# A change to a kernel

A Trainium2 kernel in Tile. Each change is traced through the code before it is run; then its result is given, and at the end why.

## The inputs

From the reference program:

~~~python
kernel_name = 'mk_conv_seq_d2_conv_nchw512_da11cf'
def setup_inputs(seed: int = 0):
    np.random.seed(seed)
    _w = jnp.asarray
    def _rec_inputs():
        import jax
        import jax.numpy as jnp
        _gk = jax.random.key(seed)
        x = -0.0002928 + 1 * jax.random.normal(jax.random.fold_in(_gk, 1), (8, 512, 32, 32), jnp.float32)
        return x
    x = _rec_inputs()
    def _L0_conv_setup():
        import jax, jax.numpy as jnp
        import numpy as np
        import math
        C = 512
        NUM_HEADS = 8
        HEAD_DIM = C // NUM_HEADS
        GROUPS = 8
        EPS = 1e-05
        key = jax.random.key(seed)
        ks = jax.random.split(key, 7)
        B, H, W = (8, 32, 32)
        x = jax.random.normal(ks[0], (B, C, H, W), dtype=jnp.float32)
        gn_scale = jax.random.normal(ks[1], (C,), dtype=jnp.float32) * 0.02 + 1.0
        gn_bias = jax.random.normal(ks[2], (C,), dtype=jnp.float32) * 0.02
        qkv_w = jax.random.normal(ks[3], (3 * C, C), dtype=jnp.float32) / math.sqrt(C)
        qkv_b = jax.random.normal(ks[4], (3 * C,), dtype=jnp.float32) * 0.02
        proj_w = jax.random.normal(ks[5], (C, C), dtype=jnp.float32) / math.sqrt(C)
        proj_b = jax.random.normal(ks[6], (C,), dtype=jnp.float32) * 0.02
        return {'x': x, 'gn_scale': gn_scale, 'gn_bias': gn_bias, 'qkv_w': qkv_w, 'qkv_b': qkv_b, 'proj_w': proj_w, 'proj_b': proj_b}
    _L0_conv_all = _L0_conv_setup()
    _L0_conv_in = {k: v for k, v in _L0_conv_all.items() if k in ('gn_scale', 'gn_bias', 'qkv_w', 'qkv_b', 'proj_w', 'proj_b', )}
    del _L0_conv_all
    def _L1_conv_setup():
        import jax, jax.numpy as jnp
        import numpy as np
        NUM_HEADS = 8
        NUM_GROUPS = 32
        EPS = 1e-05
        key = jax.random.key(seed)
        ks = jax.random.split(key, 7)
        B, C, H, W = (8, 512, 32, 32)
        x = jax.random.normal(ks[0], (B, C, H, W), dtype=jnp.float32)
        gn_w = jnp.ones((C,), dtype=jnp.float32)
        gn_b = jnp.zeros((C,), dtype=jnp.float32)
        qkv_w = jax.random.normal(ks[1], (3 * C, C), dtype=jnp.float32) * (1.0 / np.sqrt(C))
        qkv_b = jnp.zeros((3 * C,), dtype=jnp.float32)
        proj_w = jax.random.normal(ks[2], (C, C), dtype=jnp.float32) * (1.0 / np.sqrt(C))
        proj_b = jnp.zeros((C,), dtype=jnp.float32)
        return {'x': x, 'gn_w': gn_w, 'gn_b': gn_b, 'qkv_w': qkv_w, 'qkv_b': qkv_b, 'proj_w': proj_w, 'proj_b': proj_b}
    _L1_conv_all = _L1_conv_setup()
    _L1_conv_in = {k: v for k, v in _L1_conv_all.items() if k in ('gn_w', 'gn_b', 'qkv_w', 'qkv_b', 'proj_w', 'proj_b', )}
    del _L1_conv_all
    return {
        "x": x,
        "L0_conv_gn_scale": _L0_conv_in["gn_scale"],
        "L0_conv_gn_bias": _L0_conv_in["gn_bias"],
        "L0_conv_qkv_w": _L0_conv_in["qkv_w"],
        "L0_conv_qkv_b": _L0_conv_in["qkv_b"],
        "L0_conv_proj_w": _L0_conv_in["proj_w"],
        "L0_conv_proj_b": _L0_conv_in["proj_b"],
        "L1_conv_gn_w": _L1_conv_in["gn_w"],
        "L1_conv_gn_b": _L1_conv_in["gn_b"],
        "L1_conv_qkv_w": _L1_conv_in["qkv_w"],
        "L1_conv_qkv_b": _L1_conv_in["qkv_b"],
        "L1_conv_proj_w": _L1_conv_in["proj_w"],
        "L1_conv_proj_b": _L1_conv_in["proj_b"],
    }
~~~

## The kernel

This version passes the check below. Parts that the changes do not touch are left out, as marked.

~~~python
import math
from collections import deque
from contextlib import ExitStack
from functools import partial
import concourse.bass as bass
import concourse.tile as tile
from concourse import mybir
from concourse.bass import ts
from concourse.masks import make_identity
F32 = mybir.dt.float32
I32 = mybir.dt.int32
AF = mybir.ActivationFunctionType
ALU = mybir.AluOpType
AX = mybir.AxisListType
DEP = mybir.DependencyInfo(mybir.DependencyClass.Sync, mybir.DependencyReason.DATA)
P = 128
HEADS = 8
EPS = 1e-5
GROUPS = (8, 32)
GAMMA, BETA, QB, KB, VB, PB = range(6)
SUM_MIN, SUM_MAX = 2.0**-20, 2.0**60
def name_of(i):
    return getattr(i, "ins", i).name
def fast_path(ctx, tc, x, qkv_wT, proj_wT, vecs, groups, out, flag):
    nc = tc.nc
    B, C, N = x.shape
    CC = C // P
    D = C // HEADS
    NT = N // P
    FD = 512
    NH = N // FD
    H = P // 2
    FD2 = FD // 2
    BL = 32
    SCALE = 1.0 / math.sqrt(D)
    INNER = {"q": (2, 5, 4, 3), "k": (1, 2, 7, 5, 4, 3), "o": (2, 3, 4)}
    assert D == H and C == FD
    def pool(name, bufs, **kw):
        return ctx.enter_context(tc.tile_pool(name=name, bufs=bufs, **kw))
    const = pool("const", 1)
    wpool = pool("wpool", 1)
    xnpool = pool("xnpool", 1)
    aopool = pool("aopool", 1)
# ... lines 44 to 46 left out
    accpool = pool("accpool", 2)
    tpool = pool("tpool", 1)
    tmppool = pool("tmppool", 1)
    trpool = pool("trpool", 2)
    rbpool = pool("rbpool", 1)
    small = pool("small", 2)
# ... lines 53 to 55 left out
    sbank = [ps.tile([P, 2, FD], F32, tag=f"s{i}", name=f"s{i}") for i in range(2)]
    apair = [ps.tile([P, 2, FD], F32, tag=f"a{i}", name=f"a{i}") for i in range(2)]
    abank = [apair[i // 2][:, i % 2, :] for i in range(4)]
    turns = [t[:, i, :] for i in range(2) for t in (*sbank, *apair)]
    vec = const.tile([P, 2, 6, CC], F32, name="vec")
    gmat = const.tile([P, 2, P], F32, name="gmat")
    ones = const.tile([P, H], F32, name="ones")
    half = const.tile([P, CC], F32, name="half")
    okay = const.tile([P, 2 * BL], F32, name="okay")
    asum = const.tile([P, 2 * B * CC], F32, name="asum")
    inner_left = [
        {
            sel: mids.tile([P, len(ks), 3, P], F32, tag=f"il{sel}{l}", name=f"il{sel}{l}")
# ... lines 69 to 72 left out
    mid = [mids.tile([C, N], F32, tag=f"mid{b}", name=f"mid{b}") for b in range(B)]
    units = [(l, b) for l in range(2) for b in range(B)]
    def gate(*insts):
        n = nc.tensor.nop(nofuse=True)
        n = getattr(n, "ins", n)
        for i in insts:
            tc.add_manual_dep(n, name_of(i), DEP, reason="tiles of the PE run independently")
    def load_x(u, tiles, first=0):
        l, b = units[u]
        src = x[b] if l == 0 else mid[b]
        for c, t in enumerate(tiles, first):
            nc.sync.dma_start(t, src[c * P : (c + 1) * P, :])
    def load_xn(u):
        t = xnpool.tile([P, CC, N], F32, tag="xn", name=f"xn_{u}")
        load_x(u, [t[:, c, :] for c in range(CC)])
        return t
    def load_res(u):
        tiles = [ppool.tile([P, N], F32, tag="p", name=f"x_{u}_{c}") for c in range(CC)]
        load_x(u, tiles)
        return tiles
    def load_weights(l, which=range(3), after=None):
        mats = []
        src = qkv_wT[l].rearrange("(c p) o -> p c o", p=P)
        for i in which:
            a = wpool.tile([P, CC, C], F32, tag=f"w{i}", name=f"w{i}_{l}")
            n = nc.sync.dma_start(a, src[:, :, i * C : (i + 1) * C])
            if after is not None:
                tc.add_manual_dep(
                    getattr(n, "ins", n), name_of(after), DEP, reason="x comes first"
                )
                after = None
            mats.append(a)
        return mats
    def mix_weights(l, mats, engine, first=0):
        lefts, parts = [], []
        add, sub = engine.tensor_add, engine.tensor_sub
        for i, a in enumerate(mats, first):
            a11, a12 = a[:, :2, :FD2], a[:, 2:, :FD2]
            a21, a22 = a[:, :2, FD2:], a[:, 2:, FD2:]
            s1, s2, s4 = (
                wpool.tile([P, 2, FD2], F32, tag=f"s{k}w{i}", name=f"s{k}w{i}_{l}")
                for k in (1, 2, 4)
            )
            parts += [
                partial(add, s1, a21, a22), partial(sub, s2, s1, a11),
                partial(sub, a21, a11, a21), partial(sub, s4, a12, s2),
            ]
            lefts.append({1: a11, 2: a12, 3: s4, 4: a22, 5: s1, 6: s2, 7: a21})
        return lefts, parts
    def mix_right(name, low, high):
        b11, b12 = low[:, :, :FD], low[:, :, FD:]
        b21, b22 = high[:, :, :FD], high[:, :, FD:]
        factors = {1: b11, 2: b21, 3: b22, 7: b12}
        def part(i):
            if i == 0:
                for k, n in ((5, 1), (6, 2), (4, 4)):
                    factors[k] = tpool.tile([P, 2, FD], F32, tag=f"{name[0]}{n}", name=f"{name}_t{n}")
            t1, t2, t4 = (factors[k] for k in (5, 6, 4))
            nc.vector.tensor_sub(
                *((t1, b12, b11), (t2, b22, t1), (t4, b21, t2), (b12, b22, b12))[i]
            )
        return factors, [partial(part, i) for i in range(4)]
    def mix_inner(b, t, engine):
        b11, b12 = b[:, 0, :FD2], b[:, 0, FD2:]
        b21, b22 = b[:, 1, :FD2], b[:, 1, FD2:]
        t1, t2, t3, t4 = (t[:, i, :] for i in range(4))
        sub = engine.tensor_sub
        return {1: b11, 2: b21, 3: b22, 4: t4, 5: t1, 6: t2, 7: t3}, [
            partial(sub, t1, b12, b11), partial(sub, t2, b22, t1),
            partial(sub, t3, b22, b12), partial(sub, t4, b21, t2),
        ]
    def inner_lefts(k, left, made):
        a11, a12 = left[:, 0, :P], left[:, 1, :P]
        a21, a22 = left[:, 0, P:], left[:, 1, P:]
        s1, s2, s4 = made
        return {1: a11, 2: a12, 3: s4, 4: a22, 5: s1, 6: s2, 7: a21}
    def mix_inner_in(b, t, engine):
        sub = engine.tensor_sub
        b11, b12 = b[:, 0, :FD2], b[:, 0, FD2:]
        b21, b22 = b[:, 1, :FD2], b[:, 1, FD2:]
        t1, t2, t4 = (t[:, i, :] for i in range(3))
        sub(t1, b12, b11)
        sub(t2, b22, t1)
        sub(b12, b22, b12)
        sub(t4, b21, t2)
        return {1: b11, 2: b21, 3: b22, 4: t4, 5: t1, 6: t2, 7: b12}
    def mix_inner_left(l, lefts):
        sub = nc.gpsimd.tensor_sub
        def part(sel, n, k, room, after=None):
            left = lefts[sel][k]
            s1, s2, s4 = (room[:, j * P : (j + 1) * P] for j in range(3))
            a11, a12 = left[:, 0, :P], left[:, 1, :P]
            a21, a22 = left[:, 0, P:], left[:, 1, P:]
            first = nc.gpsimd.tensor_add(s1, a21, a22)
            first = getattr(first, "ins", first)
            if after is not None:
                tc.add_manual_dep(first, name_of(after), DEP, reason="spread over attention")
            sub(s2, s1, a11)
            sub(a21, a11, a21)
            sub(s4, a12, s2)
            nc.sync.dma_start(inner_left[l][sel][:, n], room.rearrange("p (s o) -> p s o", s=3))
        return [partial(part, sel, n, k) for sel in lefts for n, k in enumerate(INNER[sel])]
    def left_rooms(name, pool, tag, cols):
        t = pool.tile([P, cols], F32, tag=tag, name=name)
        return [t[:, i : i + 3 * P] for i in range(0, cols - 3 * P + 1, 3 * P)]
    def load_inner_left(u):
        l, _ = units[u]
        flat = vpool.tile([P, NT, C], F32, tag="v", name=f"il_{u}").rearrange("p t o -> p (t o)")
        made, end = {}, 0
        for sel in "qk":
            ks = INNER[sel]
            first, end = end, end + len(ks) * 3 * P
            part = flat[:, first:end].rearrange("p (k s o) -> p k s o", s=3, o=P)
            nc.sync.dma_start(part, inner_left[l][sel])
            made[sel] = {k: [part[:, j, i, :] for i in range(3)] for j, k in enumerate(ks)}
        return made
    def load_proj(l, tag):
        w = wpool.tile([P, CC, C], F32, tag=tag, name=f"wproj_{l}_{tag}")
        nc.sync.dma_start(w, proj_wT[l].rearrange("(c p) o -> p c o", p=P))
        return w
    def norm_parts(u, xs, lo=0, hi=CC):
        l, _ = units[u]
        st = {}
        n = hi - lo
        def work(name):
            return small.tile([P, CC], F32, tag=name, name=f"{name}_{u}_{lo}")[:, :n]
        def stats(c, h):
            if c == lo and h == 0:
                st["stats"] = small.tile([P, CC, NH, 6], F32, tag="stats", name=f"stats_{u}_{lo}")
                st["mv"] = small.tile([P, CC, 2], F32, tag="mv", name=f"mv_{u}_{lo}")[:, :n, :]
            st["last"] = nc.vector.bn_stats(st["stats"][:, c - lo, h, :], xs[:, c, ts(h, FD)])
        def aggregate():
            for c in range(n):
                st["last"] = nc.vector.bn_aggr(
                    st["mv"][:, c, :], st["stats"][:, c, :, :].rearrange("p h s -> p (h s)")
                )
        def grouped(bank, rhs, *after):
            gate(*after)
            for r in range(2):
                rows = slice(r * H, (r + 1) * H)
                nc.tensor.matmul(
                    bank[rows, :n], gmat[rows, l, rows], rhs[rows], start=True, stop=True
                )
        def means(bank, *after):
            grouped(bank, st["mv"][:, :, 0], st["last"], *after)
            mean = st["mean"] = work("mean")
            nc.vector.tensor_copy(mean, bank[:, :n])
            d = work("d")
            nc.vector.tensor_sub(d, st["mv"][:, :, 0], mean)
            d2 = work("d2")
            nc.vector.tensor_mul(d2, d, d)
            e = st["e"] = work("e")
            st["last"] = nc.vector.tensor_add(e, d2, st["mv"][:, :, 1])
        def variances(bank, *after):
            grouped(bank, st["e"], st["last"], *after)
            var = st["var"] = work("var")
            st["last"] = nc.vector.tensor_scalar_add(var, bank[:, :n], EPS)
            y = st["y"] = work("y")
            nc.gpsimd.tensor_tensor(y, var, half[:, :n], ALU.pow)
        def scales():
            y, var = st["y"], st["var"]
# ... lines 234 to 241 left out
            st["scale"] = work("scale")
            nc.vector.tensor_mul(st["scale"], rstd, vec[:, l, GAMMA, lo:hi])
            ms = work("ms")
            nc.vector.tensor_mul(ms, st["mean"], st["scale"])
            st["shift"] = work("shift")
            nc.vector.tensor_sub(st["shift"], vec[:, l, BETA, lo:hi], ms)
        def apply(c, h):
            cols = xs[:, c, ts(h, FD)]
            nc.scalar.activation(
                cols, cols, AF.Identity,
                bias=st["shift"][:, c - lo : c - lo + 1], scale=st["scale"][:, c - lo : c - lo + 1],
            )
        def apply_now(c, h):
            cols = xs[:, c, ts(h, FD)]
            nc.vector.tensor_scalar(
                cols, cols, st["scale"][:, c - lo : c - lo + 1], st["shift"][:, c - lo : c - lo + 1],
                ALU.mult, ALU.add,
            )
        return st, stats, aggregate, means, variances, scales, apply, apply_now
    def norm_first(xs, weights, mixing):
        bank = sbank[1][:, 0, :]
        (
            (first, stats_1, aggregate_1, means_1, variances_1, scales_1, apply_1, apply_now_1),
            (second, stats_2, aggregate_2, means_2, variances_2, scales_2, apply_2, apply_now_2),
        ) = (norm_parts(0, xs, lo, lo + 2) for lo in (0, 2))
        def idle_products(n, of=gmat.rearrange("p l m -> p (l m)")):
            for _ in range(n):
                nc.tensor.matmul(
                    sbank[0][:, 0, : 2 * P], of[:, :P], of[:, : 2 * P], start=True, stop=True
                )
        idle_products(3, xs[:, 0, :])
        for h in range(NH):
            stats_1(0, h)
        mixing_w = weights(first["last"])
        for h in range(NH):
            stats_1(1, h)
        aggregate_1()
        stats_2(2, 0)
        means_1(bank)
        idle_products(3)
        stats_2(2, 1)
        variances_1(bank)
        idle_products(4)
        for h in range(NH):
            stats_2(3, h)
        aggregate_2()
        scales_1()
        apply_now_1(0, 0)
        apply_1(1, 0)
        apply_now_1(0, 1)
        apply_1(1, 1)
        means_2(bank, first["last"])
        idle_products(3)
        mixing_w[0]()
        def rest():
            variances_2(bank)
            mixing[0]()
            scales_2()
            for h in (1, 0):
                apply_now_2(2, h)
                apply_2(3, h)
            mixing[1]()
            mixing_w[1]()
        return rest, mixing_w
    class Unit:
# ... lines 307 to 322 left out
    def blocks(name, left, right, tokens, c11, others, done, u3_in, summed, inner={}, rests=None,
               u2_in=(trpool, "tr"), between=None, behind=None, p1=None):
        bx, by, bz = apair[0], sbank[0], apair[1]
        sums, taken = [], []
        def products(bank, k, start, stop, between=None):
            block_product(bank, left[k], right[k], tokens, start, stop, between)
        def inner_products(bank, k, first=False):
            if k not in inner:
                products(bank, k, first, k != 5)
# ... lines 332 to 340 left out
            }
            def step(j):
                nc.tensor.matmul(
                    dst[j], a[j], b[j], start=j in (1, 5) or first and j in (2, 4),
                    stop=j not in (1, 6), skip_group_check=True,
                )
                if j in to:
                    taken.append(nc.scalar.copy(to[j], dst[j]))
# ... lines 349 to 351 left out
        def fold(rest):
            add = nc.gpsimd.tensor_add
            add(rest[:, 0, FD2:], rest[:, 0, FD2:], rest[:, 1, FD2:])
            add(rest[:, 1, FD2:], rest[:, 1, :FD2], rest[:, 1, FD2:])
        def add_rest(r, h, rest, alone=None):
            if rest is not None:
                fold(rest)
                rests(r, h, rest, alone)
        def work(pool, tag, k):
            sums.append(pool.tile([P, 2, FD], F32, tag=tag, name=f"{k}_{name}"))
            return sums[-1]
# ... lines 363 to 388 left out
        rest = inner_products(bx, 2, fresh)
# ... lines 390 to 404 left out
        rest = inner_products(by, 4)
# ... lines 406 to 410 left out
        rest = inner_products(bz, 3)
# ... lines 412 to 417 left out
    def plain_sum(_, to, bank, more):
        nc.vector.tensor_add(to, bank, more)
    ORDER, ORDER_5, ORDER_1 = (1, 2, 3, 6, 5, 4, 7), (1, 5, 2, 6, 3, 4, 7), (2, 3, 1, 4, 5, 6, 7)
    def room_of(pool, tag):
        return lambda name: pool.tile([P, 2, FD], F32, tag=tag, name=name)
    def inner_of(w, sel, left):
        x, z, s1 = apair[0], apair[1], sbank[1]
# ... lines 425 to 439 left out
    def projections(w, rest, between=None):
        u = w.u
        l, _ = units[u]
        w.last = {"q": [], "k": [], "v": []}
        g = 0
        def done(_):
            nonlocal g
            g += 1
            for part in rest.get(g, ()):
                part()
        early = {"q": {}, "k": {}, "v": {}}
        if between is not None:
            copies = []
            def behind():
                for i, sel, bank, pool, tag in (
                    (1, "k", apair[1], ppool, "p"), (2, "v", sbank[1], rbpool, "rb")
                ):
                    block_product(bank, w.lefts[i][1], w.right[1], sel == "v", True, True)
                    p1 = pool.tile([P, 2, FD], F32, tag=tag, name=f"p1_{sel}_{u}")
                    copies.append(partial(nc.scalar.copy, p1, bank))
                    early[sel]["p1"] = p1
# ... lines 461 to 484 left out
            def summed(r, to, bank, more):
                for i in range(2):
                    pr = 2 * r + i
                    nc.vector.scalar_tensor_tensor(
                        to[:, i, :], bank[:, i, :], vec[:, l, bias, pr : pr + 1], more[:, i, :],
                        ALU.add, ALU.add,
                    )
            def others(r, h, bank, more, part=None):
                for i in range(2):
                    pr = 2 * r + i
                    n = FD if part is None or i == 0 else FD2
                    to, one, two = tiles[pr][:, h * FD : h * FD + n], bank[:, i, :n], more[:, i, :n]
                    w.last[sel].append(
                        nc.vector.tensor_add(to, one, two) if h else
                        nc.vector.scalar_tensor_tensor(
                            to, one, vec[:, l, bias, pr : pr + 1], two, ALU.add, ALU.add
                        )
                    )
            def rests(r, h, rest, alone=None):
                add = nc.gpsimd.tensor_add
                for i in range(2):
                    cols = tiles[2 * r + i][:, ts(h, FD)]
                    if alone is not None and i == 1:
                        add(cols[:, FD2:], alone[:, 1, FD2:], rest[:, 1, FD2:])
                        w.last[sel].append(add(cols[:, :FD2], cols[:, :FD2], rest[:, 1, :FD2]))
                    else:
                        w.last[sel].append(add(cols, cols, rest[:, i, :]))
# ... lines 512 to 518 left out
        def values():
            w.v = vpool.tile([P, NT, C], F32, tag="v", name=f"v_{u}")
            def of_tokens(t):
                return t.rearrange("p a (b o) -> p (a b) o", b=2)
            def v11(bank, more, _):
                to, cols = w.v[:, : NT // 2, :FD2], of_tokens(bank)
                w.last["v"].append(
                    nc.scalar.copy(to, cols) if more is None else
                    nc.vector.tensor_add(to, cols, of_tokens(more))
                )
            def v_others(r, h, bank, more, _=None):
                w.last["v"].append(
                    nc.vector.tensor_add(
                        w.v[:, ts(h, NT // 2), ts(r, FD2)], of_tokens(bank), of_tokens(more)
                    )
                )
# ... lines 535 to 544 left out
        if not w.v_first:
            values()
    def project(w, after):
        l, b = units[w.u]
        dst = mid[b] if l == 0 else out[b]
        g = 0
        def plus(to, o, cols, more):
            return nc.vector.scalar_tensor_tensor(
                to, cols, vec[:, l, PB, o : o + 1], more, ALU.add, ALU.add
            )
        def done(sums):
            nonlocal g
            g += 1
            for i in range(2):
                if g == 2:
                    u2 = sums[1][:, i, :]
                    plus(u2, i, w.res[i][:, FD:], u2)
                elif g == 4:
                    u3 = sums[2][:, i, :]
                    plus(u3, 2 + i, w.res[2 + i][:, FD:], u3)
                elif g == 5:
                    p1 = sums[0][:, i, :]
                    plus(p1, 2 + i, w.res[2 + i][:, :FD], p1)
            after(g)
        results = {}
        def store(o, h):
            nc.sync.dma_start(dst[o * P : (o + 1) * P, ts(h, FD)], results[o, h])
        def c11(bank, *_):
            for i in range(2):
                cols = results[i, 0] = w.res[i][:, :FD]
                plus(cols, i, bank[:, i, :], cols)
        def others(r, h, bank, more, _=None):
            for i in range(2):
                o = 2 * r + i
                results[o, h] = more[:, i, :]
                w.evac[h] = nc.vector.tensor_add(more[:, i, :], bank[:, i, :], more[:, i, :])
                if (r, h) == (1, 1):
                    store(o, h)
        def rests(r, h, rest, _):
            for i in range(2):
                o = 2 * r + i
                cols = results[o, h]
                nc.gpsimd.tensor_add(cols, cols, rest[:, i, :])
                store(o, h)
        w.evac = [None, None]
        x, z, s1 = apair[0], apair[1], sbank[1]
        tmp = room_of(tmppool, "tmp")
        plan = {
            2: (s1, z, ORDER, tmp), 4: (x, s1, ORDER, tmp), 3: (s1, x, ORDER, room_of(accpool, "acc"))
        }
        inner = {k: (*w.inner_o[k], *plan[k]) for k in w.inner_o}
        w.taken = blocks(
            f"o_{w.u}", w.left, w.right_o, False, c11, others, done, (rbpool, "rb"), plain_sum, inner, rests
        )
# ... lines 599 to 601 left out
        def products(g, c):
            o, h = divmod(g, NH)
            nc.tensor.matmul(
                turns[g], w.wproj[:, c, ts(o, P)], w.ao[c // 2][:, c % 2, ts(h, FD)],
                start=(c == 0), stop=(c == CC - 1),
            )
# ... lines 608 to 610 left out
        for part in rest:
# ... lines 612 to 620 left out
    def attention(w, at_step, at_end):
        u = w.u
        w.ao = [
            aopool.tile([P, 2, N], F32, tag=f"ao{i}", name=f"ao_{u}_{i}") for i in range(2)
# ... lines 625 to 627 left out
        state = {"exp": [], "p": [], "free": [[], []], "acc": {}}
        tmps = tmppool.tile([P, 2, FD], F32, tag="tmp", name=f"tmp_{u}")
        def scores(s):
# ... lines 631 to 659 left out
            p = ppool.tile([P, 2, FD], F32, tag="p", name=f"p_{u}_{s}")
# ... lines 661 to 664 left out
        def products(s):
# ... lines 666 to 675 left out
            for r in range(2):
                rows = slice(r * H, (r + 1) * H)
                for j in range(2):
                    lo = pr * P + j * D
                    nc.tensor.matmul(
                        banks[r][j * H : (j + 1) * H, :],
                        w.v[rows, t, lo : lo + D],
                        p[rows, j, :],
                        start=(t == 0),
                        stop=(t == NT - 1),
                    )
        def summed(s, p):
            c, t = divmod(s, NT)
            if t == 0:
                state["first"] = p
                return
            acc = state["acc"].get(c)
            if t == 1:
                acc = accpool.tile([P, 2, FD], F32, tag="acc", name=f"acc_{u}_{c}")
                state["acc"][c] = acc
                nc.vector.tensor_add(acc, state["first"], p)
            else:
                nc.vector.tensor_add(acc, acc, p)
        def evacuate(c):
            pr, qh = divmod(c, NH)
            banks = abank[2 * (c % 2) : 2 * (c % 2) + 2]
            tmp = tmps[:, c % 2, :]
            i0 = nc.scalar.copy(tmp, banks[0])
            i1 = nc.vector.tensor_add(w.ao[pr // 2][:, pr % 2, ts(qh, FD)], banks[1], tmp)
            state["free"][c % 2] = [i0, i1]
        def transposed(c):
            tr = trpool.tile([P, 2, FD], F32, tag="tr", name=f"tr_{u}_{c}")
            nc.vector.transpose(tr, state["acc"].pop(c))
            state["tr"] = tr
        def reduced(c):
            pr, qh = divmod(c, NH)
            if qh == 0:
                state["red"] = small.tile([P, 2, NH, FD // BL], F32, tag="red", name=f"red_{u}_{pr}")
            red = state["red"]
            nc.vector.tensor_reduce(
                red[:, :, qh, :], state["tr"].rearrange("p j (f i) -> p j f i", i=BL), AX.X, ALU.add
            )
            if qh == NH - 1:
                lt = small.tile([BL, P // BL - 1, 2 * BL], F32, tag="lt", name=f"lt_{u}_{pr}")
                for k in range(1, P // BL):
                    nc.sync.dma_start(
                        lt[:, k - 1, :], red[k * BL : (k + 1) * BL].rearrange("i j h f -> i (j h f)")
                    )
                state["lt"] = lt
        def reciprocals(pr):
            def work(name):
                return small.tile([BL, 2 * BL], F32, tag=name, name=f"{name}_{u}_{pr}", bufs=1)
            lt = state["lt"]
            one, two, tot, rows, rec = map(work, ("one", "two", "tot", "rows", "rec"))
            nc.vector.tensor_add(
                one, state["red"][:BL].rearrange("i j h f -> i (j h f)"), lt[:, 0, :]
            )
            nc.vector.tensor_add(two, lt[:, 1, :], lt[:, 2, :])
            nc.vector.tensor_add(tot, one, two)
            nc.vector.transpose(rows, tot)
# ... lines 736 to 739 left out
            drec = dram.tile([2, N], F32, tag="drec", name=f"drec_{u}_{pr}")
            nc.sync.dma_start(
                drec.rearrange("j (p i) -> p j i", i=BL), rec.rearrange("p (j i) -> p j i", i=BL)
            )
            rb = rbpool.tile([P, N], F32, tag="rb", name=f"rb_{u}_{pr}")
            for j in range(2):
                nc.sync.dma_start(
                    rb[j * H : (j + 1) * H, :], drec[j : j + 1, :].to_broadcast([H, N])
                )
            state["rb"] = rb
        def divide(pr):
            col = u * CC + pr
            nc.vector.scalar_tensor_tensor(
                w.ao[pr // 2][:, pr % 2, :], w.ao[pr // 2][:, pr % 2, :], 1.0, state["rb"], ALU.mult, ALU.mult,
                accum_out=asum[:, col : col + 1],
            )
        def add_bias(pr, h):
            cols = w.ao[pr // 2][:, pr % 2, ts(h, FD)]
            nc.scalar.activation(
                cols, cols, AF.Identity, bias=vec[:, units[u][0], VB, pr : pr + 1]
            )
        follow = {s: [s - 1] for s in range(NT, n_steps)}
        follow.update({s: [s - 2] for s in range(2, NT - 1)})
        follow[NT - 1] = [NT - 3, NT - 2]
        follow[n_steps - 2] = []
        follow[n_steps - 1] = [n_steps - 3, n_steps - 2]
        for s in range(n_steps):
            c, t = divmod(s, NT)
            p = scores(s)
            for done in follow.get(s, ()):
                products(done)
            if t == 0 and c > 0:
                evacuate(c - 1)
                transposed(c - 1)
            if t == 2 and c > 0:
                reduced(c - 1)
            if c % NH == 1 and t == 0 and c > 1:
                reciprocals(c // NH - 1)
            if c % NH == 1 and t == 6 and c > 1:
                divide(c // NH - 1)
            if c % NH == 0 and t in (2, 3) and c > 2:
                add_bias(c // NH - 2, t - 2)
            summed(s, p)
            at_step(s, state)
        products(n_steps - 1)
        at_end()
# ... lines 786 to 790 left out
        def bias_last():
            for h in range(NH):
                add_bias(CC - 1, h)
        w.right_o, mixing = mix_right(f"o_{u}", *w.ao)
        parts = {
            3: [lambda: reciprocals(CC - 1)], 10: [lambda: divide(CC - 1)], 14: [bias_last],
            17: mixing[:2], 21: [mixing[3], mixing[2]],
        }
        w.inner_o = {}
        l, _ = units[u]
        src = inner_left[l]["o"].rearrange("p k s o -> p (k s) o")
        lefts = []
        def load_left():
            n = 2 * FD // P
            t = trpool.tile([P, n, P], F32, tag="tr", name=f"lo_{u}")
            nc.sync.dma_start(t, src[:, :n, :])
            lefts.extend(t[:, i, :] for i in range(n))
        def mix_o(k):
            tag = {2: "x2", 3: "x1", 4: "x4"}[k]
            room = tpool.tile([P, 4, FD2], F32, tag=tag, name=f"ro{k}_{u}")
            if k == INNER["o"][-1]:
                w.inner_o[k] = mix_inner_in(w.right_o[k], room, nc.vector)
                lefts.append(room[:, 3, :P])
                nc.sync.dma_start(lefts[-1], src[:, len(lefts) - 1, :])
            else:
                w.inner_o[k], subs = mix_inner(w.right_o[k], room, nc.vector)
                for part in subs:
                    part()
        def finish():
            for i, k in enumerate(INNER["o"]):
                w.inner_o[k] = (inner_lefts(k, w.left[k], lefts[3 * i : 3 * i + 3]), w.inner_o[k])
        parts[15] = [load_left]
        parts[18] = [partial(mix_o, 2)]
        parts[21] += [partial(mix_o, 4), partial(mix_o, 3)]
        w.finish = finish
        return parts
    xn = xnpool.tile([P, CC, N], F32, tag="xn", name="xn_0")
    tiles = [xn[:, c, :] for c in range(CC)]
    load_x(0, tiles[:2])
    nc.sync.dma_start(gmat, groups.rearrange("l p m -> p l m"))
    load_x(0, tiles[2:], 2)
    nc.sync.dma_start(vec, vecs.rearrange("p (l v c) -> p l v c", l=2, v=6))
    nc.vector.memset(ones, 1.0)
    nc.vector.memset(half, -0.5)
    nc.vector.memset(okay, 1.0)
    right, mixing = mix_right("x_0", xn[:, :2], xn[:, 2:])
    lefts, left_o, mixing_o = [], {}, []
    def first_weights(after):
        made, parts = mix_weights(0, load_weights(0, after=after), nc.vector)
        lefts.extend(made)
        (made,), parts_o = mix_weights(0, [load_proj(0, "wproj")], nc.vector, 3)
        left_o.update(made)
        mixing_o.extend(parts_o)
        return parts
    between, mixing_w = norm_first(xn, first_weights, mixing)
    rest = {g: mixing_w[i : i + 2] for i, g in ((2, 1), (8, 3), (10, 5), (4, 8), (6, 10))}
    rest[12] = mixing_o
    old = None
    for u in range(2 * B):
        w = Unit()
        w.u, w.right, w.lefts, w.inner = u, right, lefts, None
        w.evac_before, w.taken_before = [], []
        rest.setdefault(2, []).extend([mixing[3], mixing[2]])
        for sel in "qk":
            tiles = [
                qkpool.tile([P, N], F32, tag=sel, name=f"{sel}_{u}_{pr}") for pr in range(CC)
            ]
            setattr(w, sel, tiles)
        if u > 0:
            w.made, w.inner, parts = old.made_next, {}, {}
            for k in INNER["q"]:
                room = ppool.tile([P, 4, FD2], F32, tag="p", name=f"r{k}_{u}")
                w.inner[k], parts[k] = mix_inner(right[k], room, nc.gpsimd)
            for k, pr in ((1, 3), (7, 2)):
                room = w.k[pr].rearrange("p (a b) -> p a b", a=4)
                w.inner[k], parts[k] = mix_inner(right[k], room, nc.vector)
            for part in parts[2] + parts[5]:
                part()
            for g, k in ((2, 4), (3, 3), (5, 1), (7, 7)):
                rest.setdefault(g, []).extend(parts[k])
        if u == B - 1:
            coming, made_parts = [], []
            def mix_coming(lo, hi):
                for part in coming[1][lo:hi]:
                    part()
            def first_made():
                made_parts.extend(mix_inner_left(1, dict(zip("qk", coming[0]))))
                for room in left_rooms("lt", trpool, "tr", 2 * FD):
                    made_parts.pop(0)(room)
            rest[14].append(lambda: coming.extend(mix_weights(1, load_weights(1, (0, 1)), nc.vector)))
            for g, lo, hi in ((15, 0, 4), (17, 4, 6), (20, 6, 8)):
                rest.setdefault(g, []).append(partial(mix_coming, lo, hi))
            rest[20].append(first_made)
        if u == 0:
            def first_left_part(i, part):
                part(left_rooms(f"l{i}", tpool, ("o1", "o2", "o4")[i % 3], 2 * FD)[0])
            after = [14] * len(INNER["q"]) + [
                14 + {1: 1, 2: 3, 7: 4, 5: 5, 4: 6, 3: 7}[k] for k in INNER["k"]
            ]
            for i, part in enumerate(mix_inner_left(0, dict(zip("qk", lefts)))):
                rest.setdefault(after[i], []).append(partial(first_left_part, i, part))
        projections(w, rest, between)
        between = None
        if old is not None:
            old.res = load_res(old.u)
        nxt = None
        if u + 1 < 2 * B:
            xn = load_xn(u + 1)
            nxt = norm_parts(u + 1, xn)
            right, mixing = mix_right(f"x_{u + 1}", xn[:, :2], xn[:, 2:])
        else:
            again = load_xn(u)
            w.res = [again[:, c, :] for c in range(CC)]
            w.wproj = load_proj(1, "w0")
        left_parts = []
        if u == B - 1:
            lefts = coming[0]
            rooms = left_rooms("lw2", wpool, "w2", CC * C)
            for k in (1, 2, 4):
                rooms += left_rooms(f"ls{k}", wpool, f"s{k}w2", 2 * FD2)
            made_parts = [
                partial(part, rooms[i % len(rooms)]) for i, part in enumerate(made_parts)
            ]
        def stats_of(*which):
            for i in which if nxt is not None else ():
                nxt[1](i // NH, i % NH)
        if old is not None:
            old.left = left_o
            old.finish()
            stats_after = {3: (0, 1, 2), 4: (3,), 6: (4, 5), 7: (6, 7)}
            def after(g):
                stats_of(*stats_after.get(g, ()))
                if u == B - 1:
                    for part in {3: made_parts[:3], 7: made_parts[3:]}.get(g, ()):
                        part()
            project(old, after)
            if u == B - 1:
                left_v, mixing_w = mix_weights(1, load_weights(1, (2,)), nc.vector, 2)
                lefts = lefts + left_v
                left_parts = [
                    lambda _, i=i: [part() for part in mixing_w[i : i + 2]] for i in (0, 2)
                ]
            w.evac_before, w.taken_before = old.evac, old.taken
            if u == B:
                (left_o,), mixing_o = mix_weights(1, [load_proj(1, "wproj")], nc.vector, 3)
                left_parts = [
                    lambda _, i=i: [part() for part in mixing_o[i : i + 2]] for i in (0, 2)
                ]
        if u % B == 0:
            left_parts = left_parts + [
                lambda step, i=i, part=part: part(
                    left_rooms(f"lo{i}_{u}", tpool, f"o{i}", 2 * FD)[0], step
                )
                for i, part in zip(
                    (1, 2, 4), mix_inner_left(units[u][0], {"o": left_o})
                )
            ]
        def at_step(s, state):
            if nxt is None:
                return
            st, stats, aggregate, means, variances, scales, apply, _ = nxt
            c, t = divmod(s, NT)
            if left_parts and t in (3, 7) and s >= 3 * NT - 1:
                left_parts.pop(0)(state["exp"][-1])
            pair = (c + 1) % 2
            free = state["free"][pair]
            late = int(u == 0)
            if late and NT // 2 <= s < 2 * NT and s % 3 != 2:
                stats_of((s - NT // 2) * 2 // 3)
            if c == 1 + late and t == 1:
                aggregate()
            elif c == 1 + late and t == 3:
                means(abank[2 * pair], *free)
                free[:] = [st["last"]]
            elif c == 1 + late and t == 5:
                variances(abank[2 * pair], *free)
                free[:] = [st["last"]]
            elif c == 2 + late and t == 0:
                scales()
            elif late and 3 <= c < 6 and t in (3, 5, 7):
                i = 3 * (c - 3) + (t - 3) // 2
                if i < CC * NH:
                    apply(i // NH, i % NH)
            elif not late and 2 <= c < 2 + CC and t in (4, 6):
                apply(c - 2, int(t == 6))
            elif c == 2 + CC and t in (2, 5):
                mixing[int(t == 5)]()
        def at_end():
            if u + 1 < 2 * B:
                w.made_next = load_inner_left(u + 1)
        rest = attention(w, at_step, at_end)
        old = w
    both = const.tile([P, 1], F32, name="both")
    def verdict():
        fin = small.tile([P, 2 * B * CC], F32, tag="fin", name="fin", bufs=1)
        nc.vector.tensor_scalar(fin, asum, 0.0, 0.0, ALU.mult, ALU.is_equal)
        low = small.tile([P, 2], F32, tag="low", name="low", bufs=1)
        nc.vector.tensor_reduce(low[:, 0:1], fin, AX.X, ALU.min)
        nc.vector.tensor_reduce(low[:, 1:2], okay, AX.X, ALU.min)
        nc.vector.tensor_mul(both, low[:, 0:1], low[:, 1:2])
    project_last(old, [part for g in (3, 10, 14) for part in rest[g]] + [verdict])
    nc.tensor.matmul(turns[0][:1, :1], both, ones[:, :1], start=True, stop=True)
    nc.scalar.copy(flag, turns[0][:1, :1])
def general_path(ctx, tc, x, qkv_wT, proj_wT, vecs, groups, out):
    nc = tc.nc
    B, C, N = x.shape
    CC = C // P
    D = C // HEADS
    NT = N // P
    FD = 512
    NH = N // FD
    QC = 256
    KT = FD // P
    SCALE = 1.0 / math.sqrt(D)
    def pool(name, bufs, **kw):
        return ctx.enter_context(tc.tile_pool(name="g" + name, bufs=bufs, **kw))
# ... lines 1007 to 1009 left out
    aopool = pool("aopool", CC)
    vpool = pool("vpool", NT)
    qkpool = pool("qkpool", 1)
    ppool = pool("ppool", 2)
# ... lines 1014 to 1017 left out
    def bank(name):
        return ps_1.tile([P, FD], F32, tag="bank", name="g" + name)
    vec = const.tile([P, 2, 6, CC], F32, name="gvec")
    nc.sync.dma_start(vec, vecs.rearrange("p (l v c) -> p l v c", l=2, v=6))
    gmat = const.tile([P, 2, P], F32, name="ggmat")
    nc.sync.dma_start(gmat, groups.rearrange("l p m -> p l m"))
    wqkv, wproj = [], []
    for l in range(2):
        w = const.tile([P, CC, 3 * C], F32, name=f"gwqkv_{l}")
        nc.sync.dma_start(w, qkv_wT[l].rearrange("(c p) o -> p c o", p=P))
        wqkv.append(w)
        w = const.tile([P, CC, C], F32, name=f"gwproj_{l}")
        nc.sync.dma_start(w, proj_wT[l].rearrange("(c p) o -> p c o", p=P))
        wproj.append(w)
    ident = const.tile([P, P], F32, name="gident")
    make_identity(nc, ident)
    def group_norm(l, xs):
        def work(name, *shape):
            return small.tile([P, *(shape or (CC,))], F32, tag=name, name=f"g{name}_{l}")
# ... lines 1037 to 1059 left out
        nc.vector.reciprocal(r0, s0)
        s1 = work("s1")
        nc.vector.tensor_mul(s1, var, r0)
        s2 = work("s2")
        nc.vector.tensor_add(s2, s1, s0)
        s3 = work("s3")
        nc.vector.tensor_scalar_mul(s3, s2, 0.5)
        rstd = work("rstd")
        nc.vector.reciprocal(rstd, s3)
# ... lines 1069 to 1075 left out
        for c in range(CC):
            t = xnpool.tile([P, N], F32, tag="xn", name=f"gxn_{l}_{c}")
# ... lines 1078 to 1082 left out
    def layer(l, b, xs):
        xn = group_norm(l, xs)
        vT = []
        for t in range(NT):
# ... lines 1087 to 1092 left out
            v = vpool.tile([P, C], F32, tag="v", name=f"gv_{l}_{t}")
# ... lines 1094 to 1096 left out
        for pr in range(CC):
            q = qkpool.tile([P, N], F32, tag="q", name=f"gq_{l}_{pr}")
            k = qkpool.tile([P, N], F32, tag="k", name=f"gk_{l}_{pr}")
            ao = aopool.tile([P, N], F32, tag="ao", name=f"gao_{l}_{pr}")
# ... lines 1101 to 1119 left out
            for chunk in range(N // QC):
                pav = bank(f"pav_{l}_{pr}_{chunk}")
                for j in range(2):
                    rows = slice(j * D, (j + 1) * D)
                    pts = ptpool.tile([P, NT, QC], F32, tag="pts", name=f"gpts_{l}_{pr}_{chunk}_{j}")
                    for col in range(QC // P):
                        i = chunk * (QC // P) + col
                        name = f"{l}_{pr}_{i}_{j}"
                        s = ps_s.tile([P, N], F32, tag="s", name=f"gs_{name}")
# ... lines 1129 to 1133 left out
                        nmax = small.tile([P, 1], F32, tag="nmax", name=f"gnmax_{name}")
                        nc.vector.tensor_reduce(nmax, s, AX.X, ALU.max, negate=True)
                        p = ppool.tile([P, N], F32, tag="p", name=f"gp_{name}")
                        sums = small.tile([P, 1], F32, tag="sums", name=f"gsums_{name}")
                        nc.scalar.activation(p, s, AF.Exp, bias=nmax, accum_out=sums)
                        rsum = small.tile([P, 1], F32, tag="rsum", name=f"grsum_{name}")
# ... lines 1140 to 1170 left out
    with tc.For_i(0, B, 1) as b:
        xs = []
        for c in range(CC):
            t = xpool.tile([P, N], F32, tag="x", name=f"gx_{c}")
# ... lines 1175 to 1182 left out
def attention_blocks_kernel(tc, x, qkv_wT, proj_wT, vecs, groups, out):
    nc = tc.nc
    with tc.tile_pool(name="flag", bufs=1) as keep:
        flag = keep.tile([1, 1], I32, name="flag")
        with ExitStack() as ctx:
            ctx.enter_context(tc.manual_schedule())
            fast_path(ctx, tc, x, qkv_wT, proj_wT, vecs, groups, out, flag)
        good = nc.values_load(flag[0:1, 0:1], min_val=0, max_val=P)
        with tc.If(good < P, preferred_fallthrough_block=False):
            with ExitStack() as ctx:
                general_path(ctx, tc, x, qkv_wT, proj_wT, vecs, groups, out)
def kernel(**inputs):
# ... lines 1195 to 1198 left out
    B, C, H, W = given["x"].shape
# ... lines 1200 to 1222 left out
    aps = {
        name: nc.dram_tensor(name, a.shape, mybir.dt.from_np(a.dtype), kind="ExternalInput").ap()
        for name, a in arrays.items()
    }
    out = nc.dram_tensor("out_dram", (B, C, H * W), F32, kind="ExternalOutput").ap()
# ... lines 1228 to 1240 left out
~~~

## The check

Each version is built for the chip and then run in the instruction-level simulator with its race detector on. The run must end, and the outputs must be finite and agree with the reference within bounds. A version can fail by a data race, a semaphore race, a deadlock, NaN or inf, wrong values, a read of memory that it has not written, or a refusal by the build. The simulator fills memory that was never written with NaN and refuses most reads of bytes that still belong to an earlier tile. Tile gives a tile its slot at its first write; tiles of one tag take their slots in the order in which the code first writes them, while other ready work may be reordered; a deadlock over slots is found when the kernel is built.

## Change 1, to the kernel above

~~~diff
--- before.py
+++ after.py
@@ -158,19 +158,22 @@
         return {1: b11, 2: b21, 3: b22, 4: t4, 5: t1, 6: t2, 7: b12}
     def mix_inner_left(l, lefts):
         sub = nc.gpsimd.tensor_sub
-        def part(sel, n, k, room, after=None):
+        def part(sel, n, k, room, later=None):
             left = lefts[sel][k]
             s1, s2, s4 = (room[:, j * P : (j + 1) * P] for j in range(3))
             a11, a12 = left[:, 0, :P], left[:, 1, :P]
             a21, a22 = left[:, 0, P:], left[:, 1, P:]
-            first = nc.gpsimd.tensor_add(s1, a21, a22)
-            first = getattr(first, "ins", first)
-            if after is not None:
-                tc.add_manual_dep(first, name_of(after), DEP, reason="spread over attention")
+            nc.gpsimd.tensor_add(s1, a21, a22)
             sub(s2, s1, a11)
             sub(a21, a11, a21)
             sub(s4, a12, s2)
-            nc.sync.dma_start(inner_left[l][sel][:, n], room.rearrange("p (s o) -> p s o", s=3))
+            out = partial(
+                nc.sync.dma_start, inner_left[l][sel][:, n], room.rearrange("p (s o) -> p s o", s=3)
+            )
+            if later is None:
+                out()
+            else:
+                later.append(out)
         return [partial(part, sel, n, k) for sel in lefts for n, k in enumerate(INNER[sel])]
     def left_rooms(name, pool, tag, cols):
         t = pool.tile([P, cols], F32, tag=tag, name=name)
@@ -810,8 +813,9 @@
             room = tpool.tile([P, 4, FD2], F32, tag=tag, name=f"ro{k}_{u}")
             if k == INNER["o"][-1]:
                 w.inner_o[k] = mix_inner_in(w.right_o[k], room, nc.vector)
-                lefts.append(room[:, 3, :P])
-                nc.sync.dma_start(lefts[-1], src[:, len(lefts) - 1, :])
+                if u != B:
+                    lefts.append(room[:, 3, :P])
+                    nc.sync.dma_start(lefts[-1], src[:, len(lefts) - 1, :])
             else:
                 w.inner_o[k], subs = mix_inner(w.right_o[k], room, nc.vector)
                 for part in subs:
@@ -819,7 +823,17 @@
         def finish():
             for i, k in enumerate(INNER["o"]):
                 w.inner_o[k] = (inner_lefts(k, w.left[k], lefts[3 * i : 3 * i + 3]), w.inner_o[k])
-        parts[15] = [load_left]
+        def make_left():
+            rooms = [
+                r for i in range(2) for r in left_rooms(f"lo{i}_{u}", trpool, "tr", 2 * FD)
+            ]
+            for room, part in zip(rooms, mix_inner_left(l, {"o": left_o})):
+                part(room)
+                lefts.extend(room[:, j * P : (j + 1) * P] for j in range(3))
+        if u == B:
+            parts[20] = [make_left]
+        else:
+            parts[15] = [load_left]
         parts[18] = [partial(mix_o, 2)]
         parts[21] += [partial(mix_o, 4), partial(mix_o, 3)]
         w.finish = finish
@@ -845,7 +859,7 @@
     between, mixing_w = norm_first(xn, first_weights, mixing)
     rest = {g: mixing_w[i : i + 2] for i, g in ((2, 1), (8, 3), (10, 5), (4, 8), (6, 10))}
     rest[12] = mixing_o
-    old = None
+    old, behind_loads = None, []
     for u in range(2 * B):
         w = Unit()
         w.u, w.right, w.lefts, w.inner = u, right, lefts, None
@@ -868,6 +882,9 @@
                 part()
             for g, k in ((2, 4), (3, 3), (5, 1), (7, 7)):
                 rest.setdefault(g, []).extend(parts[k])
+        if u == B + 1:
+            for g, part in zip((9, 10, 12, 13), mixing_o):
+                rest.setdefault(g, []).append(part)
         if u == B - 1:
             coming, made_parts = [], []
             def mix_coming(lo, hi):
@@ -876,16 +893,21 @@
             def first_made():
                 made_parts.extend(mix_inner_left(1, dict(zip("qk", coming[0]))))
                 for room in left_rooms("lt", trpool, "tr", 2 * FD):
-                    made_parts.pop(0)(room)
+                    made_parts.pop(0)(room, behind_loads)
             rest[14].append(lambda: coming.extend(mix_weights(1, load_weights(1, (0, 1)), nc.vector)))
             for g, lo, hi in ((15, 0, 4), (17, 4, 6), (20, 6, 8)):
                 rest.setdefault(g, []).append(partial(mix_coming, lo, hi))
             rest[20].append(first_made)
         if u == 0:
             def first_left_part(i, part):
-                part(left_rooms(f"l{i}", tpool, ("o1", "o2", "o4")[i % 3], 2 * FD)[0])
+                tag = ("o1", "o2", "o4")[i % 3]
+                part(left_rooms(f"l{i}", tpool, tag, 2 * FD)[0])
             after = [14] * len(INNER["q"]) + [
                 14 + {1: 1, 2: 3, 7: 4, 5: 5, 4: 6, 3: 7}[k] for k in INNER["k"]
+            ]
+            rest[13] = [
+                partial(first_left_part, i, part)
+                for i, part in enumerate(mix_inner_left(0, {"o": left_o}))
             ]
             for i, part in enumerate(mix_inner_left(0, dict(zip("qk", lefts)))):
                 rest.setdefault(after[i], []).append(partial(first_left_part, i, part))
@@ -898,6 +920,9 @@
             xn = load_xn(u + 1)
             nxt = norm_parts(u + 1, xn)
             right, mixing = mix_right(f"x_{u + 1}", xn[:, :2], xn[:, 2:])
+            for transfer in behind_loads:
+                transfer()
+            behind_loads.clear()
         else:
             again = load_xn(u)
             w.res = [again[:, c, :] for c in range(CC)]
@@ -928,30 +953,18 @@
                 left_v, mixing_w = mix_weights(1, load_weights(1, (2,)), nc.vector, 2)
                 lefts = lefts + left_v
                 left_parts = [
-                    lambda _, i=i: [part() for part in mixing_w[i : i + 2]] for i in (0, 2)
+                    lambda i=i: [part() for part in mixing_w[i : i + 2]] for i in (0, 2)
                 ]
             w.evac_before, w.taken_before = old.evac, old.taken
             if u == B:
                 (left_o,), mixing_o = mix_weights(1, [load_proj(1, "wproj")], nc.vector, 3)
-                left_parts = [
-                    lambda _, i=i: [part() for part in mixing_o[i : i + 2]] for i in (0, 2)
-                ]
-        if u % B == 0:
-            left_parts = left_parts + [
-                lambda step, i=i, part=part: part(
-                    left_rooms(f"lo{i}_{u}", tpool, f"o{i}", 2 * FD)[0], step
-                )
-                for i, part in zip(
-                    (1, 2, 4), mix_inner_left(units[u][0], {"o": left_o})
-                )
-            ]
         def at_step(s, state):
             if nxt is None:
                 return
             st, stats, aggregate, means, variances, scales, apply, _ = nxt
             c, t = divmod(s, NT)
             if left_parts and t in (3, 7) and s >= 3 * NT - 1:
-                left_parts.pop(0)(state["exp"][-1])
+                left_parts.pop(0)()
             pair = (c + 1) % 2
             free = state["free"][pair]
             late = int(u == 0)
~~~

### Trace

1. Hunks in order.
- `mix_inner_left.part`: drops the manual dependency. The store to `inner_left[l][sel][:, n]` is issued at once or appended to `later`.
- `mix_o`: for `u == B` the ninth piece is no longer loaded into `room[:, 3, :P]`.
- `make_left`: takes two tiles of tag "tr", computes the nine pieces and stores them; it sits in `parts[20]` for u = 8, in place of `load_left` at 15.
- `behind_loads`: new list, filled by `first_made` (u = 7) and drained after `load_xn(u + 1)`.
- u = 9: `mixing_o` parts are added at g = 9, 10, 12, 13.
- u = 0: `rest[13]` runs the three "o" parts in tags o1, o2, o4.
- `left_parts`: the lambdas lose their argument, and the u = 8 and `u % B == 0` lists go.

2. Does every call still match its signature? The only remaining `left_parts` come from u = 7, `lambda i=i: ...` over (0, 2), and `left_parts.pop(0)()` passes nothing. `part(sel, n, k, room, later=None)` is called with a room only (u = 0, `make_left`, the `made_parts` partials) or with `behind_loads`. The local `out` in `part` hides the kernel's `out`, which `part` does not otherwise use; `project` reads the outer one. Closed.

3. Layer 0, "o". Who writes `left_o` before g = 13? `norm_first` calls `weights(first["last"])`, so `left_o.update(made)` has run before the loop. `rest[12] = mixing_o` writes s1, s2, a21 and s4 on Vector. At g = 13 the parts for k = 2, 3, 4 read a12, s4, a22. The in-place `sub(a21, a11, a21)` changes a12 and a22 of the outer split only after `s4 = a12 - s2` was written at g = 12. The Vector-to-GpSimd order comes from tracked accesses to the same tiles. No key 13 existed in `rest` (keys 1, 3, 5, 8, 10, 12, plus 2), so the assignment loses nothing.

4. Rooms at u = 0. i = 0, 1, 2 take o1, o2, o4, each 1024 columns, first room [0:384]. At g = 14 the q parts i = 0..3 take o1, o2, o4, o1. Each reuse waits for the earlier tile's store, which waits for its own GpSimd add and subtractions. Names `l0`, `l1`, `l2` are now used twice. Is a repeated name fatal? The printed kernel already repeats `xn_15`: `load_xn(u + 1)` at u = 14 and `again = load_xn(u)` at u = 15, same pool and tag. The repeated `l` names share pool, tag and shape in the same way. Attention's `mix_right(f"o_{u}", ...)` also takes "o" tags, but its writes start in `rest[17]` of the next unit. Closed.

5. Is `inner_left[0]["o"]` complete before its read? The three stores for n = 0, 1, 2 are issued at g = 13 of u = 0. `load_left` runs at g = 15 of u = 1. The DRAM tile is tracked, so the load waits for completion rather than queue order.

6. Layer 1, "o". At u = 8, after `project(old)` with old = 7, `left_o, mixing_o` become layer 1. Nothing mixes in attention 8. At u = 9 the zip gives mixing_o[0] at 9 (s1), [1] at 10 (s2 from s1), [2] at 12 (a21), [3] at 13 (s4 from s2). The formula order is kept. `parts[10]` keeps divide and gains one item. No printed reader of layer 1 `left_o` falls before g = 13: `project(7)` used `old.left = left_o` with layer 0, because the assignment came before the reload. Tags s1w3, s2w3 and s4w3 have one slot each and the layer 0 tiles had their last reads in project(7). Closed.

7. `make_left` at g = 20, u = 9. It reads `left_o` through the closure at call time, hence layer 1, and `l` from `units[8]` is 1. `left_rooms` with 1024 columns gives offsets `range(0, 641, 384)` = 0, 384: two rooms per tile, four in all, three used. Each part leaves s1, s2, s4 in 128-column slices, so `lefts` has 3 × 3 = 9 entries ordered k = 2, 3, 4. `finish` slices [0:3], [3:6], [6:9] in INNER order. At g = 21 `mix_o(4)` skips its append, so nothing is added twice. The slice layout [s1, s2, s4] agrees with `s1, s2, s4 = made`.

8. Do two "tr" tiles fit at g = 20? `trpool` has two slots. The q and k projections' u2 also goes into "tr" by the default `u2_in`. Lines of `blocks` are left out, so its release point is not visible. The demand at u = 7 can be compared: `load_left` holds one slot from g = 15 until project, and `first_made` at g = 20 takes another. That needs the last u2 to be finished with before that take. At u = 9 no `load_left` is held; lo0 can take the free slot and lo1 the one left by u2. Both peaks are two tiles held from g = 20 to project, so the demand matches one already met. One difference remains: `lt` could be stored quickly, but no printed "tr" request lies between g = 20 and project(8), whose blocks use `(rbpool, "rb")`. Attention 9's `transposed` comes after project(8), so both are released by then. The hidden `inner_of` lines concern q and k.

9. Later readers of layer 1 pieces. `part(room)` in `make_left` has `later` None, so all three stores go out at g = 20 of u = 9. Attention 9's `load_left` runs at g = 15 of u = 10. For units 9 to 15 the in-place edit is not repeated, since make_left exists for u = 8 alone.

10. The deferred stores. At u = 7, g = 20 two q parts fill `lt`'s rooms and append two transfers. They are issued after `load_xn(8)`, in the same iteration. Could the Sync queue lock? Ahead of them are `load_res` and `load_xn(8)`, waiting for projection readers of "p" and "xn"; those readers need no `lt` store. The next "tr" writer is attention 7's transpose, later in program order, so `lt` keeps its bytes. `load_inner_left(8)` comes in `at_end` of u = 7, after all ten q/k stores. `clear()` prevents a second issue.

11. The removed dependency only spread work over attention; its GpSimd instructions have tracked operands. GpSimd sees only SBUF in all moved parts, which respects the Trainium skill's page on PSUM that GpSimd cannot touch PSUM. GpSimd sub after add in the same partitions stays within each core's own sixteen partitions, and Tile adds waits anyway.

12. Weighing. No certain fault was found. The riskiest new access is the pair of "tr" tiles at g = 20 of u = 9; the equal demand at u = 7, a held `load_left` plus `lt`, closes it as far as printed lines allow. The second risk, reading unmixed layer 1 factors, is closed by the zip over (9, 10, 12, 13) before g = 20. The forecast is a pass, with a small remainder for a slot deadlock in left-out lines.

Verdict before the run: it passes the check (chance of passing: 87 in 100).

### Result

The version deadlocked.

~~~text
DeadlockException: Deadlock detected!
Tile u2_o_8_13955 (needed by I-13956, InstTensorTensor from kernel.py::422) is waiting for a slot of tag 'tr' of pool 'trpool' (bufs=2); all of that tag's slots are held by lo0_8_13894, lo1_8_13895.
If the tiles on a line above must be live at the same time, raise bufs= for their tag or give some of them another tag.
  line 1241, in kernel: with tile.TileContext(nc) as tc:
~~~

## Trying a fix

The message says that `u2_o_8` waits for one of the two slots of tag 'tr' while `lo0_8` and `lo1_8` hold both. `project` passes `(rbpool, "rb")` to `blocks` as `u3_in`; `u2_in` keeps its default `(trpool, "tr")`. So the projection of unit 8 needs a 'tr' slot, while `finish` puts pieces of both tiles into `w.inner_o`, which the same `blocks` call likely reads after u2's first write. `load_left` held one tile, with the ninth piece in `room[:, 3, :P]`; the line `rooms = [` in `make_left` made it two. A repair must leave one 'tr' tile live into `project`. The second can be brief: its store frees it, and its three pieces return to the first tile's last 256 columns and to that old place. `lt` is no such slip: it is only stored.

~~~diff
--- before.py
+++ after.py
@@ -814,7 +814,6 @@
             if k == INNER["o"][-1]:
                 w.inner_o[k] = mix_inner_in(w.right_o[k], room, nc.vector)
-                if u != B:
-                    lefts.append(room[:, 3, :P])
-                    nc.sync.dma_start(lefts[-1], src[:, len(lefts) - 1, :])
+                lefts.append(room[:, 3, :P])
+                nc.sync.dma_start(lefts[-1], src[:, len(lefts) - 1, :])
             else:
                 w.inner_o[k], subs = mix_inner(w.right_o[k], room, nc.vector)
@@ -825,10 +824,11 @@
                 w.inner_o[k] = (inner_lefts(k, w.left[k], lefts[3 * i : 3 * i + 3]), w.inner_o[k])
         def make_left():
-            rooms = [
-                r for i in range(2) for r in left_rooms(f"lo{i}_{u}", trpool, "tr", 2 * FD)
-            ]
+            t = trpool.tile([P, 2 * FD], F32, tag="tr", name=f"lo0_{u}")
+            rooms = [t[:, : 3 * P], t[:, 3 * P : 6 * P]]
+            rooms += left_rooms(f"lo1_{u}", trpool, "tr", 2 * FD)[:1]
             for room, part in zip(rooms, mix_inner_left(l, {"o": left_o})):
                 part(room)
-                lefts.extend(room[:, j * P : (j + 1) * P] for j in range(3))
+            nc.sync.dma_start(t[:, 6 * P :].rearrange("p (s o) -> p s o", s=2), src[:, 6:8, :])
+            lefts.extend(t[:, j * P : (j + 1) * P] for j in range(8))
         if u == B:
             parts[20] = [make_left]
~~~

`lo1_8` is now last read by its store, which waits only for GpSimd, so `u2_o_8` gets its slot. `lo0_8` holds eight pieces and `mix_o(3)` appends the ninth, which keeps the three slices of `finish` in order. The loads read DRAM bytes just stored, and Tile tracks that tile, so they wait for the store. No tag or space is added. The remaining risk is a second deadlock or a race behind the first, in later units or left-out lines. Chance of passing: 87 in 100.

The patched version passed the check.

The pass confirms that one 'tr' tile kept for `project(8)` suffices; that products follow u2's first write was guessed from left-out lines. The patch, not run on a chip, cures the fault but gives up keeping three pieces in SBUF: they are read back. A `part` taking separate slices might write them in place. The try names the wrong call for the ninth piece: `INNER["o"][-1]` is 4, so `mix_o(4)` appends it, not `mix_o(3)`. Its "must leave one 'tr' tile" is too strict as well, since the message also allows more slots or another tag, where there is room. "waits only for GpSimd" is too narrow: `lo1_8`'s store also stands behind earlier Sync transfers.

## Why change 1 failed

The deciding rule comes from the message: a tile's first write waits until a slot of its tag is free, and a slot stays taken until its tile's last use. Tiles whose last read in `project` waits for a first write by `blocks` to a tile of the same tag, or for work behind that write, must therefore leave a slot free for that tile, and defaults such as `u2_in` count among these requests. Before the change, `load_left` with its eight pieces and the ninth in `mix_o`'s tile kept that slot free.

On a chip. The build stops while the instructions are being ordered, so no program exists and nothing reaches a chip.

The trace in hindsight. Step 8 went wrong. It held that no 'tr' request lies "between g = 20 and project(8), whose blocks use `(rbpool, "rb")`", taking that pair for `u2_in`. Counting arguments against `def blocks(...)` shows that `project(8)` itself asks for a third tile.

The comparison with u = 7 in step 8 was also false. `lt` is finished once its subtractions and two transfers are done, and those transfers are issued before `project(6)`, so its slot comes free for u2 of `project(6)`. `lo0` and `lo1` are read inside `project(8)`. Equal counts at g = 20 said nothing about when each tile ends; in the patched version `lo1` ends with its store, as `lt` does.

Step 10 errs likewise: the next 'tr' writer after `lt` is u2 of `project(6)`, not attention 7's transpose. Step 12 rested its pass on step 8.

To carry over. When a change adds a tile to a tag, list every request for that tag up to the last read of the new tile, matching positional arguments to parameters and counting defaults such as `u2_in`, and compare last reads rather than only the number of tiles held.
